# A change to a kernel

A Trainium2 kernel in Tile for eight cores. Each change is traced through the code before it is run; then its result is given, and at the end why.

## The inputs

From the reference program:

~~~python
kernel_name = 'mk_macaron_d1_jaxref_r2_a7ff87'
~~~

The reference program's inputs, by name, type and shape, before any split over the cores:

~~~text
L0_attn_x: bfloat16 [1, 4096, 1024]
L0_attn_W_in: bfloat16 [2048, 1024]
L0_attn_conv_w: bfloat16 [1024, 4]
L0_attn_conv_b: bfloat16 [1024]
L0_attn_W_xproj: bfloat16 [96, 1024]
L0_attn_W_dt: bfloat16 [1024, 64]
L0_attn_b_dt: bfloat16 [1024]
L0_attn_A_log: bfloat16 [1024, 16]
L0_attn_Dskip: bfloat16 [1024]
L0_attn_W_out: bfloat16 [1024, 1024]
L0_ffn_weight: bfloat16 [1024, 1024]
L0_ffn_bias: bfloat16 [1024]
~~~

## The kernel

This version passes the check below. Parts that the changes do not touch are left out, as marked.

~~~python
from contextlib import ExitStack
import concourse.bass as bass
import concourse.tile as tile
from concourse import mybir
from concourse.masks import make_identity
F32 = mybir.dt.float32
BF16 = mybir.dt.bfloat16
F16 = mybir.dt.float16
ALU = mybir.AluOpType
AF = mybir.ActivationFunctionType
AX = mybir.AxisListType
P = 128
D = 1024
KB = D // P
NST = 16
# ... lines 16 to 21 stand in the diff
    ch = ("core_a", "core_b", "hbm")
    return {
        "L0_attn_W_in": (None, ch),
        "L0_attn_W_out": (None, ch),
        "L0_ffn_weight": (None, ch),
        "L0_attn_conv_w": (ch, None),
        "L0_attn_conv_b": (ch,),
        "L0_attn_W_xproj": (None, ch),
        "L0_attn_W_dt": (ch, None),
# ... lines 31 to 34 left out
def kernel(tc, ins, outs):
    nc = tc.nc
    ins = {k: v[tuple(slice(None) for _ in v.shape)] for k, v in ins.items()}
    outs = [o[tuple(slice(None) for _ in o.shape)] for o in outs]
    pid = nc.sync.partition_id()
    x_d = ins["L0_attn_x"].rearrange("a t d -> (a t) d")
    out_d = outs[0].rearrange("a t d -> (a t) d")
    bc_d = [nc.dram_tensor(f"bc_scratch{c}", [96, CT], F16) for c in range(NCH)]
    with ExitStack() as es:
        const = es.enter_context(tc.tile_pool(name="const", bufs=1))
        work = es.enter_context(tc.tile_pool(name="work", bufs=2))
        stage = es.enter_context(tc.tile_pool(name="stage", bufs=4))
        scanp = es.enter_context(tc.tile_pool(name="scanp", bufs=3))
        bcp = es.enter_context(tc.tile_pool(name="bcp", bufs=4))
        psw = es.enter_context(tc.tile_pool(name="psw", bufs=2, space=bass.MemoryType.PSUM))
        psy = es.enter_context(tc.tile_pool(name="psy", bufs=1, space=bass.MemoryType.PSUM))
# ... lines 51 to 57 stand in the diff
        state = {"lock": None, "table": None}
        chosen = {}
        HOP = 0.2
        class Op:
            def __init__(
                self, eng, dur=0.0, deps=(), sets=None, lat=0.0, table=None, lock=None, unlock=None, dma=0.0, pre=0.0,
                post=0.0,
            ):
                self.alts = [(eng, dur, 0.0)] if isinstance(eng, str) else eng
                self.deps, self.sets, self.lat, self.table = deps, sets, lat, table
                self.lock, self.unlock, self.dma, self.pre, self.post = lock, unlock, dma, pre, post
        def Load(dma, deps=(), sets=None):
            return Op("SP", 0.4, deps=deps, sets=sets, dma=dma, pre=0.95, post=0.95)
        class Agent:
            def __init__(self, gen, prio):
                self.gen, self.prio, self.last = gen, prio, 0.0
                self.req = next(gen)
            def best(self):
                r = self.req
                t = self.last if r.deps == () else 0.0
                for d in r.deps:
                    if d not in ev:
                        return None
                    t = max(t, ev[d])
                if r.lock is not None:
                    if state["lock"] is not None:
                        return None
                    t = max(t, land.get(r.lock, 0.0))
                out = None
                for eng, dur, pen in r.alts:
                    d = dur
                    if eng == "ACT" and r.table and r.table != state["table"]:
                        d += 1.3
                    start = max(t, free[eng])
                    key = start + d + pen
                    if out is None or key < out[0]:
                        out = (key, start, d, eng)
                return out
        def run():
            while agents:
                pick = None
                for a in agents:
                    b = a.best()
                    if b is None:
                        continue
                    k = (b[1], a.prio)
                    if pick is None or k < pick[0]:
                        pick = (k, a, b)
# ... lines 106 to 113 stand in the diff
                if r.sets:
                    ev[r.sets] = a.last
                if eng == "ACT" and r.table:
                    state["table"] = r.table
                if r.lock is not None:
                    state["lock"] = a
                if r.unlock:
                    state["lock"] = None
                    land[r.unlock] = a.last
                chosen["eng"] = eng
                try:
                    a.req = next(a.gen)
                except StopIteration:
                    agents.remove(a)
        def collective(shared_outs, bodies, names, stream, dma, shared_ins=(), afters=None, gate=()):
            yield Op("POOL", 0.15, deps=gate, sets=names[0] + "sig", lock=stream, dma=0.02, pre=0.35, post=0.35)
            with tc.collective(
                replica_groups=GROUP, shared_outs=shared_outs, shared_ins=list(shared_ins), sems=len(bodies), stream=stream
            ) as cc:
                for i, (body, name) in enumerate(zip(bodies, names)):
                    deps = (names[0] + "sig",) + ((afters[i],) if afters else ())
                    yield Op(
                        "POOL", 0.12, deps=deps, sets=name, dma=dma[i] if isinstance(dma, tuple) else dma, pre=0.35, post=0.2,
                        unlock=stream if i == len(bodies) - 1 else None,
                    )
                    body(cc, cc.sems[i])
        def send_op(out, in_, **kw):
            def body(cc, sem):
# ... lines 142 to 152 stand in the diff
                afters=afters, gate=gate,
            )
        wfn = bcp.tile([P, KB, P], BF16, name="wfn", tag="cc")
        xt = [stage.tile([P, D], BF16, name="xt") for _ in range(NCH)]
        winn = bcp.tile([P, 2 * KB, P], BF16, name="winn", tag="bb")
        won = bcp.tile([P, KB, P], BF16, name="won", tag="cc")
        w_in = ins["L0_attn_W_in"].rearrange("(b p) i -> p b i", p=P)
        nc.sync.dma_start(wfn[:], ins["L0_ffn_weight"].rearrange("(b p) i -> p b i", p=P))
        nc.sync.dma_start(xt[0][:], x_d[bass.ds(pid * P, P), :])
        nc.sync.dma_start(winn[:, 0:KB, :], w_in[:, 0:KB, :])
        def load_col(name, key, w=1):
            raw = const.tile([P, w], BF16, name=name + "_r")
            src = ins[key]
# ... lines 166 to 170 left out
        for name, key, w in (
            ("cw", "L0_attn_conv_w", 4), ("cb", "L0_attn_conv_b", 1), ("bdt", "L0_attn_b_dt", 1),
            ("alog", "L0_attn_A_log", NST), ("dsk", "L0_attn_Dskip", 1),
        ):
# ... lines 175 to 179 left out
        biasr = const.tile([P, D], BF16, name="biasr")
        nc.gpsimd.memset(biasr[:], 0.0)
        nc.sync.dma_start(biasr[0:1, :], ins["L0_ffn_bias"].unsqueeze(0))
        ident = const.tile([P, P], BF16, name="ident")
# ... lines 184 to 186 left out
        mhalf = const.tile([P, 1], F32, name="mhalf")
# ... lines 188 to 190 left out
        e0 = const.tile([P, P], BF16, name="e0")
# ... lines 192 to 196 left out
        amat = const.tile([P, NST], F32, name="amat")
        cdiag = const.tile([P, 4, P], BF16, name="cdiag")
        ddiag = const.tile([P, P], BF16, name="ddiag")
        cw, cb, bdt, alog, dsk = (cols[k][1] for k in ("cw", "cb", "bdt", "alog", "dsk"))
        wfT = const.tile([P, KB, D], BF16, name="wfT")
        winu = const.tile([P, KB, D], BF16, name="winu")
        winz = const.tile([P, KB, D], BF16, name="winz")
        woutT = const.tile([P, KB, D], BF16, name="woutT")
# ... lines 205 to 208 left out
        sh = const.tile([P, 1], F32, name="sh")
        wsh = {
            "f": work.tile([P, D], BF16, name="wshf", tag="x2", bufs=2),
            "u": work.tile([P, D], BF16, name="wshu", tag="xnTc", bufs=1),
            "z": work.tile([P, D], BF16, name="wshz", tag="yT", bufs=1),
            "o": work.tile([P, D], BF16, name="wsho", tag="yr", bufs=1),
        }
        def scale_chain():
            yield Op("DVE", 0.65, deps=("wfn",), sets="acc0")
            nc.vector.tensor_reduce(
                acc[:, 0:1], wfn[:, 0:4, :], axis=AX.XY, op=ALU.add, apply_absolute_value=True
            )
            yield Op("ACT", 0.6, deps=("wfn",), sets="acc1")
            junk = work.tile([P, 512], BF16, name="junk", tag="uT", bufs=1)
            nc.scalar.activation(
                junk[:], wfn[:, 4:8, :].rearrange("p b i -> p (b i)"), AF.Abs, accum_out=acc[:, 1:2]
            )
        def late_loads():
            yield Load(1.46, deps=("tot",), sets="winzn")
            nc.sync.dma_start(winn[:, KB:, :], w_in[:, KB:, :])
            yield Load(0.8, sets="xt1")
            nc.sync.dma_start(xt[1][:], x_d[bass.ds(pid * P + CT, P), :])
            yield Op("DVE", 0.15, deps=("a0x1n",))
            for t in (won[:, 0, 0:1], xt[2][:, 0:1], xt[3][:, 0:1]):
                nc.vector.memset(t, 0.0)
# ... lines 234 to 241 stand in the diff
            for j in range(KB):
                nc.tensor.transpose(pt[:, j, :], src[:, j, :], ident[:])
            w = KB // nev
            for h in range(nev):
                yield Op("ACT", 0.9 / nev + 0.05, deps=(sets + "pt",), sets=sets + (str(h) if nev > 1 else ""))
                nc.scalar.copy(
                    wsh[key][:, h * w * P : (h + 1) * w * P],
                    pt[:, h * w : (h + 1) * w, :].rearrange("p b i -> p (b i)"),
                )
        def ternarise():
            yield Op("PE", 0.25, deps=("accs",))
            accp = bank("pc")
# ... lines 254 to 256 left out
            yield Op("DVE", 0.6, sets="tot")
            nc.vector.tensor_reduce(sh[:], accp[:, :16], axis=AX.X, op=ALU.add)
            nc.vector.tensor_scalar(nth[:], sh[:], -1.0, -0.5 * W_EPS, ALU.mult, ALU.add)
# ... lines 260 to 264 left out
            for h in range(2):
                sl = slice(h * 4, h * 4 + 4)
# ... lines 267 to 272 left out
                pt = bank("pb", (P, 4, P), BF16)
# ... lines 274 to 277 left out
        def small_consts():
# ... lines 279 to 283 left out
            yield Op("DVE", 1.0)
            nc.vector.tensor_scalar_mul(amat[:], amat[:], -1.0)
            for k in range(4):
                nc.vector.tensor_scalar_mul(cdiag[:, k, :], ident[:], cw[:, k : k + 1])
            nc.vector.tensor_scalar_mul(ddiag[:], ident[:], dsk[:, 0:1])
            yield Op("PE", 0.3)
            pt = bank("pb", (P, P), BF16)
            nc.tensor.transpose(pt[:, :96], wxn[:], ident[:96, :96])
            pt2 = bank("pb", (P, P), BF16)
            nc.tensor.transpose(pt2[:64, :], wdn[:], ident[:])
            yield Op("ACT", 0.4, sets="consts")
            nc.scalar.copy(wxT[:], pt[:, :96])
            nc.scalar.copy(wdT[:64, :], pt2[:64, :])
        def stats_dve(halves, tag, key):
            st = work.tile([P, 2, 6], F32, name="st" + tag)
            for h in range(2):
                nc.vector.bn_stats(st[:, h, :], halves[h])
            mv = work.tile([P, 2], F32, name="mv" + tag)
# ... lines 302 to 357 stand in the diff
            sl = slice(h * 512, h * 512 + 512)
            ps = bank(tag)
            nc.tensor.matmul(ps[:], e0[:], biasr[:, sl], start=True, stop=False)
            nc.tensor.matmul(ps[:], ident[:], src[:, sl], start=False, stop=False)
            for k in range(KB):
                nc.tensor.matmul(ps[:], xnT[:, k, :], wfT[:, k, sl], start=False, stop=(k == KB - 1))
            return ps
        x1nTs, ubufs, zTs, ucs, dts, dtus, yps = {}, {}, {}, {}, {}, {}, {}
        def proj_half(w, x1nT, h, tag):
            ps = bank(tag, (P, 4, P))
            for j in range(4):
                ob = h * 4 + j
                for k in range(KB):
                    nc.tensor.matmul(
                        ps[:, j, :], w[:, k, ob * P : ob * P + P], x1nT[:, k, :], start=(k == 0), stop=(k == KB - 1)
                    )
            return ps
        ln1 = {}
        def ln1_stats():
            for c in range(NCH):
                yield Op("DVE", 1.65, deps=(f"xt{c}",), sets=f"ln1{c}")
                ln1[c] = stats_dve(halves_of(xt[c]), f"l{c}", None)
# ... lines 380 to 386 stand in the diff
            pss = [ffn_half(x1, xnT, 0, "pa")]
            yield Op("PE", 2.9, deps=(k + "xn", "wfT1"), sets=k + "f1")
            pss.append(ffn_half(x1, xnT, 1, "pa"))
            x1nT = yield from evac_norm(
                pss, (k + "f0", k + "f1"), x1, "x1nT", None, F16, True, "x1nT", k + "x1n", "pa"
            )
            x1nTs[c] = x1nT
            uT = work.tile([P, KB, P], F16, name="uT", bufs=1)
            yield Op("PE", 2.6, deps=(k + "x1n", "winu"), sets=k + "u0")
# ... lines 396 to 410 stand in the diff
            yield Op("PE", 2.6, deps=gate + ("winz",) + ((f"c{c - 2}yg",) if c >= 2 else ()), sets=k + "0")
            zps[c] = [proj_half(winz, x1nTs[c], 0, "pa")]
            yield Op("PE", 2.6, sets=k + "1")
            zps[c].append(proj_half(winz, x1nTs[c], 1, "pa"))
            if fin:
                yield Op("ACT", 1.14, table="silu", sets=k)
                silu_z(c)
        def silu_z(c):
            zT = stage.tile([P, KB, P], F16, name="zT", bufs=2)
            zTs[c] = zT
            for h in range(2):
                nc.scalar.activation(zT[:, h * 4 : h * 4 + 4, :], zps[c][h][:], AF.Silu)
        def stage_b(c, with_z=True, gate=()):
            k = f"b{c}"
            yield Op("DVE", 0.1, deps=gate + (f"a{c}ub", "consts"))
            ub = ubufs[c]
            if c == 0:
                nc.vector.memset(ub[:, 0:16], 0.0)
            else:
                nc.vector.tensor_copy(ub[:, 0:16], ubufs[c - 1][:, CT : CT + 16])
            yield Op("PE", 2.2, sets=k + "cv")
            pcv = []
            for h in range(2):
                ps = bank("pb")
                for kk in range(4):
                    o = 13 + kk + h * 512
                    nc.tensor.matmul(ps[:], cdiag[:, kk, :], ub[:, o : o + 512], start=(kk == 0), stop=(kk == 3))
                pcv.append(ps)
            yield Op(
                "ACT", 2.3 if with_z else 1.14, table="silu", deps=(k + "cv",) + ((f"z{c}1",) if with_z else ()),
                sets=k + "silu",
            )
            uc = work.tile([P, CT], F16, name="uc")
            ucs[c] = uc
            for h in range(2):
# ... lines 446 to 461 stand in the diff
                    shd[:], pr[:], remote_sem=sem, reduce="R (S p) f -> S p f", op=ALU.add
                )
                cc.wait_inc(sem, inc, acquire=[shd[:]], acquire_for_writing=[pr[:]])
            xd = work.tile([96, CT], F16, name="xd", bufs=1)
            bcd = bc_d[c][:, :]
            pat = "R p f -> S (R p) f"
            yield from collective(
# ... lines 469 to 475 stand in the diff
            for h in range(2):
                ps = bank("pb")
                nc.tensor.matmul(ps[:], wdT[:], xd[:, h * 512 : h * 512 + 512], start=True, stop=True)
                pds.append(ps)
            yield Op(
                "ACT", 1.14, table="softplus", deps=(k + "pd",) + ((f"da{(c - 1) * NST - 1}",) if c >= 2 else ()),
                sets=k + "dt",
            )
            dt = work.tile([P, CT], F32, name="dt")
            dts[c] = dt
            for h in range(2):
                nc.scalar.activation(dt[:, h * 512 : h * 512 + 512], pds[h][:], AF.Softplus, bias=bdt[:, 0:1])
            yield Op(
                "DVE", 1.14, deps=(k + "dt",) + ((f"b_{(c - 1) * NST - 1}",) if c >= 2 else ()), sets=k + "dtu"
            )
# ... lines 491 to 532 stand in the diff
                for i in range(np_):
                    yield Op(
                        "PE", 5.8 / np_, deps=(k + "xn",) + ((k + f"e{i - 2}",) if i >= 2 else ()), sets=k + f"f{i}"
                    )
# ... lines 537 to 661 stand in the diff
        def start_of(c):
            return (f"s{c * NST}",)
        ev.update(start=0.0, wfn=3.5, xt0=4.4, winun=6.0, cols=7.5)
        free["DMA"] = 6.0
        az = seq(
            stage_a(0), stage_a(1, gate=("b0cv",)), stage_z(0, True), stage_a(2, gate=start_of(0)), stage_z(1, True),
            stage_a(3, gate=start_of(1)), stage_z(2, True), stage_z(3, True),
        )
        bch = seq(
            stage_b(0, False), stage_b(1, False, gate=("b0dtu",)), stage_b(2, False, gate=("y0",)),
            stage_b(3, False, gate=(f"y{NST}",)),
        )
        scale_ag = allgather([accs[:]], [acc[:]], ["accs"], "w", 0.05, afters=["acc1"], gate=("start",))
        wag = allgather(
            [wfT[:, :, 0:512], wfT[:, :, 512:], winu[:], winz[:]],
            [wsh["f"][:, 0:512], wsh["f"][:, 512:], wsh["u"][:], wsh["z"][:]],
            ["wfT0", "wfT1", "winu", "winz"], "w2", (2.95, 2.95, 5.85, 5.85),
            afters=["wshf0", "wshf1", "wshu", "wshz"],
# ... lines 680 to 686 stand in the diff
            (transposed(winn[:, 0:KB, :], "u", "pa", "wshu", ("winun",)), 1),
            (
                seq(
                    transposed(winn[:, KB:, :], "z", "pc", "wshz", ("winzn", "sh")),
                    transposed(won, "o", "pc", "wsho", ("won", "wshz")),
                ),
                3,
            ),
        ):
            agents.append(Agent(gen, prio))
        run()
~~~

## The check

Each version is built for the chip and then run in the instruction-level simulator with its race detector on. The run must end, and the outputs must be finite and agree with the reference within bounds. A version can fail by a data race, a semaphore race, a deadlock, NaN or inf, wrong values, a read of memory that it has not written, or a refusal by the build. The simulator fills memory that was never written with NaN and refuses most reads of bytes that still belong to an earlier tile. Tile gives a tile its slot at its first write; tiles of one tag take their slots in the order in which the code first writes them, while other ready work may be reordered; a deadlock over slots is found when the kernel is built.

## Change 1, to the kernel above

~~~diff
--- before.py
+++ after.py
@@ -16,6 +16,8 @@
 NCH = 4
 CT = 1024
 GROUP = [list(range(8))]
+SEGS = ((0, 0, CT), (1, 0, CT), (2, 0, CT), (3, 0, 512), (3, 512, 512))
+NSEG = len(SEGS)
 LN_EPS = 1e-5
 W_EPS = 1e-10
 def input_shard_spec():
@@ -51,7 +53,7 @@
         es.enter_context(tc.manual_schedule())
         def bank(tag, shape=(P, 512), dtp=F32):
             return psw.tile(list(shape), dtp, name="ps_" + tag, tag=tag)
-        free = {"PE": 0.0, "ACT": 0.0, "DVE": 0.0, "POOL": 0.0, "SP": 0.0, "DMA": 0.0}
+        free = {"PE": 0.0, "ACT": 0.0, "DVE": 0.0, "POOL": 0.0, "SP": 0.0, "DMA": 0.0, "X": 0.0}
         ev = {}
         land = {}
         agents = []
@@ -106,8 +108,10 @@
                 assert pick is not None, [a.req.deps for a in agents]
                 _, a, (_, start, d, eng) = pick
                 r = a.req
-                free[eng] = start + d
-                a.last = start + d + r.lat + HOP
+                a.last = start + d + r.lat
+                if eng != "X":
+                    free[eng] = start + d
+                    a.last += HOP
                 if r.dma:
                     free["DMA"] = max(start + d + r.pre, free["DMA"]) + r.dma
                     a.last = free["DMA"] + r.post + HOP
@@ -142,11 +146,8 @@
                 inc = cc.remote_dma_broadcast_einops(out, in_, remote_sem=sem, **kw)
                 cc.wait_inc(sem, inc, acquire=[out])
             return body
-        def a2a(out, in_, name, stream, after=None):
-            return collective(
-                [out], [send_op(out, in_, rearrange="R P S F -> S P R F")], [name], stream, 0.75,
-                afters=[after] if after else None, gate=(after,) if after else (),
-            )
+        def a2a(out, in_, name, stream, after, gate, dma=0.75, pat="R P S F -> S P R F"):
+            return collective([out], [send_op(out, in_, rearrange=pat)], [name], stream, dma, afters=[after], gate=gate)
         def allgather(outs_, ins_, names, stream, dma, afters=None, gate=()):
             return collective(
                 outs_, [send_op(o, i, repeat="R P F -> S P R F") for o, i in zip(outs_, ins_)], names, stream, dma,
@@ -234,8 +235,16 @@
             yield Load(1.46, sets="won")
             nc.sync.dma_start(won[:], ins["L0_attn_W_out"].rearrange("(b p) i -> p b i", p=P))
             for c in range(2, NCH):
-                yield Load(0.8, sets=f"xt{c}")
-                nc.sync.dma_start(xt[c][:], x_d[bass.ds(pid * P + c * CT, P), :])
+                yield Load(0.8 if c < NCH - 1 else 1.2, sets=f"xt{c}")
+                if c < NCH - 1:
+                    nc.sync.dma_start(xt[c][:], x_d[bass.ds(pid * P + c * CT, P), :])
+                else:
+                    for cs, lo, w in SEGS:
+                        if cs == c:
+                            t = w // 8
+                            nc.sync.dma_start(
+                                xt[c][lo // 8 : lo // 8 + t, :], x_d[bass.ds(pid * t + c * CT + lo, t), :]
+                            )
         def transposed(src, key, tag, sets, deps, nev=1):
             yield Op("PE", 0.9, deps=deps, sets=sets + "pt")
             pt = bank(tag, (P, KB, P), BF16)
@@ -302,56 +311,58 @@
             nc.vector.bn_aggr(mv[:], st[:])
             rs = work.tile([P, 1], F32, name="rs" + tag)
             nc.vector.tensor_scalar(rs[:], mv[:, 1:2], LN_EPS, None, ALU.add)
-            return mv[:, 0:1], rs, 1.0
-        def stats_sums(sq, tag):
-            sm = work.tile([P, 2], F32, name="sm" + tag)
-            nc.vector.tensor_tensor(sm[:], sq[:, 0:2], sq[:, 2:4], ALU.add)
-            nsq = work.tile([P, 1], F32, name="nsq" + tag)
-            nc.vector.tensor_scalar(nsq[:], sm[:, 0:1], -1.0 / (D * D), sm[:, 0:1], ALU.mult, ALU.mult)
-            rs = work.tile([P, 1], F32, name="rs" + tag)
-            nc.vector.scalar_tensor_tensor(rs[:], sm[:, 1:2], LN_EPS, nsq[:], ALU.add, ALU.add)
+            return mv[:, 0:1], rs[:], 1.0
+        def stats_sums(sq, tag, rows):
+            sm = work.tile([P, 2], F32, name="sm" + tag)[:rows, :]
+            nc.vector.tensor_tensor(sm, sq[:, 0:2], sq[:, 2:4], ALU.add)
+            nsq = work.tile([P, 1], F32, name="nsq" + tag)[:rows, :]
+            nc.vector.tensor_scalar(nsq, sm[:, 0:1], -1.0 / (D * D), sm[:, 0:1], ALU.mult, ALU.mult)
+            rs = work.tile([P, 1], F32, name="rs" + tag)[:rows, :]
+            nc.vector.scalar_tensor_tensor(rs, sm[:, 1:2], LN_EPS, nsq, ALU.add, ALU.add)
             return sm[:, 0:1], rs, 1.0 / D
-        def normalise(halves, mean, rs, mdiv, scale_ap, name, dtp, tag, key, xn=None):
+        def normalise(halves, mean, rs, mdiv, scale_ap, name, dtp, tag, key, xn=None, rows=P):
             yield Op("POOL", 0.5, sets=key + "p")
-            nc.gpsimd.tensor_tensor(rs[:], rs[:], mhalf[:], ALU.pow)
+            nc.gpsimd.tensor_tensor(rs, rs, mhalf[:rows, :], ALU.pow)
             yield Op("DVE", 0.5, deps=(key + "p",) + (("sh",) if scale_ap is not None else ()))
             if scale_ap is not None:
-                nc.vector.tensor_scalar(rs[:], rs[:], scale_ap, None, ALU.mult)
-            nm = work.tile([P, 1], F32, name="nm" + tag)
-            nc.vector.tensor_scalar(nm[:], mean, -mdiv, rs[:], ALU.mult, ALU.mult)
+                nc.vector.tensor_scalar(rs, rs, scale_ap[:rows, :], None, ALU.mult)
+            nm = work.tile([P, 1], F32, name="nm" + tag)[:rows, :]
+            nc.vector.tensor_scalar(nm, mean, -mdiv, rs, ALU.mult, ALU.mult)
             if xn is None:
-                xn = work.tile([P, D], dtp, name="xn" + tag, bufs=1)
+                xn = work.tile([P, D], dtp, name="xn" + tag, bufs=1)[:rows, :]
             yield Op([("ACT", 1.33, 0.0), ("DVE", 1.44 if dtp == F16 else 0.7, 1.0)])
             for h in range(2):
                 dst = xn[:, h * 512 : h * 512 + 512]
                 if chosen["eng"] == "ACT":
-                    nc.scalar.activation(dst, halves[h], AF.Identity, bias=nm[:], scale=rs[:])
+                    nc.scalar.activation(dst, halves[h], AF.Identity, bias=nm, scale=rs)
                 else:
-                    nc.vector.tensor_scalar(dst, halves[h], rs[:], nm[:], ALU.mult, ALU.add)
+                    nc.vector.tensor_scalar(dst, halves[h], rs, nm, ALU.mult, ALU.add)
             yield Op("PE", 0.7)
             pt = bank(tag, (P, KB, P), dtp)
             idt = ident if dtp == BF16 else ident16
             for j in range(KB):
-                nc.tensor.transpose(pt[:, j, :], xn[:, j * P : j * P + P], idt[:])
-            yield Op("ACT", 0.9, sets=key)
+                nc.tensor.transpose(pt[:, j, :rows], xn[:, j * P : j * P + P], idt[:rows, :rows])
+            yield Op("ACT", 0.9 if rows == P else 0.5, sets=key)
             xnT = work.tile([P, KB, P], dtp, name=name, bufs=2 if name == "x1nT" else 1)
-            nc.scalar.copy(xnT[:], pt[:])
+            nc.scalar.copy(xnT[:, :, :rows], pt[:, :, :rows])
             return xnT
-        def evac_norm(pss, evs, dst, name, scale_ap, dtp, src_psum, tag, key, ptag):
-            sq = work.tile([P, 4], F32, name="sq" + ptag)
-            xn = work.tile([P, D], dtp, name="xn" + ptag, bufs=1)
+        def evac_norm(pss, evs, dst, name, scale_ap, dtp, src_psum, tag, key, ptag, rows=P):
+            sq = work.tile([P, 4], F32, name="sq" + ptag)[:rows, :]
+            xn = work.tile([P, D], dtp, name="xn" + ptag, bufs=1)[:rows, :]
+            dst = dst[:rows, :]
+            pss = [p[:rows, :] for p in pss]
             for h in range(2):
                 sl = slice(h * 512, h * 512 + 512)
                 yield Op("ACT", 0.5, deps=(evs[h],), sets=key + f"s{h}")
-                nc.scalar.activation(dst[:, sl], pss[h][:], AF.Copy, accum_out=sq[:, 2 * h : 2 * h + 1])
+                nc.scalar.activation(dst[:, sl], pss[h], AF.Copy, accum_out=sq[:, 2 * h : 2 * h + 1])
                 yield Op("ACT", 0.5, sets=key + f"q{h}")
                 nc.scalar.activation(
-                    xn[:, sl], pss[h][:], AF.Square, scale=1.0 / 32.0, accum_out=sq[:, 2 * h + 1 : 2 * h + 2]
+                    xn[:, sl], pss[h], AF.Square, scale=1.0 / 32.0, accum_out=sq[:, 2 * h + 1 : 2 * h + 2]
                 )
             yield Op("DVE", 0.6, deps=(key + "s1", key + "q1"))
-            mean, rs, mdiv = stats_sums(sq, ptag)
-            halves = [p[:] for p in pss] if src_psum else halves_of(dst)
-            return (yield from normalise(halves, mean, rs, mdiv, scale_ap, name, dtp, ptag, key, xn))
+            mean, rs, mdiv = stats_sums(sq, ptag, rows)
+            halves = pss if src_psum else halves_of(dst)
+            return (yield from normalise(halves, mean, rs, mdiv, scale_ap, name, dtp, ptag, key, xn, rows))
         def halves_of(t):
             return [t[:, 0:512], t[:, 512:1024]]
         def ffn_half(src, xnT, h, tag):
@@ -380,7 +391,7 @@
         def stage_a(c, gate=()):
             k = f"a{c}"
             x1 = xt[c]
-            yield Op("POOL", 0.0, deps=gate + (f"ln1{c}",))
+            yield Op("X", 0.0, deps=gate + (f"ln1{c}",))
             mean, rs, mdiv = ln1[c]
             xnT = yield from normalise(halves_of(x1), mean, rs, mdiv, sh[:, 0:1], "xnTa", BF16, "pa", k + "xn")
             yield Op("PE", 2.9, deps=(k + "xn", "wfT0"), sets=k + "f0")
@@ -396,15 +407,34 @@
             p0 = proj_half(winu, x1nT, 0, "pa")
             yield Op("PE", 2.6, deps=(k + "x1n",), sets=k + "u1")
             p1 = proj_half(winu, x1nT, 1, "pa")
-            yield Op("ACT", 0.5, deps=(k + "u0",))
-            nc.scalar.copy(uT[:, 0:4, :], p0[:])
-            yield Op("ACT", 0.5, deps=(k + "u1",), sets=k + "u")
-            nc.scalar.copy(uT[:, 4:8, :], p1[:])
+            def evac():
+                yield Op("ACT", 0.5, deps=(k + "u0",))
+                nc.scalar.copy(uT[:, 0:4, :], p0[:])
+                yield Op("ACT", 0.5, deps=(k + "u1",), sets=k + "u")
+                nc.scalar.copy(uT[:, 4:8, :], p1[:])
+            agents.append(Agent(evac(), 2))
             if c >= 2:
-                yield Op("POOL", 0.0, deps=(k + "u", f"b{c - 1}cv"))
+                yield Op("X", 0.0, deps=(k + "u1", f"b{c - 1}cv"))
             ub = work.tile([P, 16 + CT], F16, name="ub")
             ubufs[c] = ub
-            yield from a2a(ub[:, 16:].rearrange("p (r f) -> p r f", r=8), uT[:], k + "ub", "ub", after=k + "u")
+            segs = [s for s in SEGS if s[0] == c]
+            if len(segs) == 1:
+                yield from a2a(
+                    ub[:, 16:].rearrange("p (r f) -> p r f", r=8), uT[:], k + "ub", "ub", k + "u", (k + "u1",)
+                )
+            else:
+                outs_, bodies = [], []
+                for _, lo, w in segs:
+                    t = w // 8
+                    o = ub[:, 16 + lo : 16 + lo + w].rearrange("p (r f) -> p r f", r=8)
+                    outs_.append(o)
+                    bodies.append(
+                        send_op(o, uT[:, :, lo // 8 : lo // 8 + t], rearrange="R P S F -> S P R F")
+                    )
+                names = [k + f"ub_{i}" for i in range(len(segs) - 1)] + [k + "ub"]
+                yield from collective(
+                    outs_, bodies, names, "ub", 0.5, afters=[k + "u"] * len(segs), gate=(k + "u1",)
+                )
         zps = {}
         def stage_z(c, fin, gate=()):
             k = f"z{c}"
@@ -446,16 +476,18 @@
                 nc.scalar.activation(uc[:, h * 512 : h * 512 + 512], pcv[h][:], AF.Silu, bias=cb[:, 0:1])
             if with_z:
                 silu_z(c)
-            yield Op("PE", 0.6)
+            yield Op("PE", 0.6, sets=k + "px")
             pxs = []
             for h in range(2):
                 ps = bank("pb")
                 nc.tensor.matmul(ps[:96, :], wxT[:], uc[:, h * 512 : h * 512 + 512], start=True, stop=True)
                 pxs.append(ps)
-            yield Op("ACT", 1.0, sets=k + "pr")
             pr = work.tile([96, CT], F16, name="pr", bufs=1)
-            for h in range(2):
-                nc.scalar.copy(pr[:, h * 512 : h * 512 + 512], pxs[h][:96, :])
+            def evac():
+                yield Op("ACT", 1.0, deps=(k + "px",), sets=k + "pr")
+                for h in range(2):
+                    nc.scalar.copy(pr[:, h * 512 : h * 512 + 512], pxs[h][:96, :])
+            agents.append(Agent(evac(), 0))
             shd = work.tile([12, CT], F16, name="shd", bufs=1)
             def rs_body(cc, sem):
                 inc = cc.remote_dma_broadcast_einops(
@@ -469,7 +501,7 @@
                 [shd[:], xd[:], bcd],
                 [rs_body, send_op(xd[:], shd[:], repeat=pat), send_op(bcd, shd[:], repeat=pat)],
                 [k + "rs", k + "agx", k + "ag"], "rs", (1.1, 0.55, 0.55), shared_ins=[pr[:]],
-                afters=[k + "pr", k + "rs", k + "rs"],
+                afters=[k + "pr", k + "rs", k + "rs"], gate=(k + "pr",),
             )
             yield Op("PE", 0.6, deps=(k + "agx",), sets=k + "pd")
             pds = []
@@ -491,42 +523,51 @@
             dtu = work.tile([P, CT], BF16, name="dtu")
             nc.vector.tensor_tensor(dtu[:], uc[:], dt[:], ALU.mult)
             dtus[c] = dtu
-        def stage_c(c):
-            k = f"c{c}"
-            yield Op("ACT", 1.0, deps=(f"y{c * NST + NST - 1}",), sets=k + "y")
-            py = yps[c]
+        def stage_c(g):
+            c, lo, w_seg = SEGS[g]
+            k = f"c{g}"
+            T, t0 = w_seg // 8, lo // 8
             yT = work.tile([P, CT], BF16, name="yT", tag="yT", bufs=1)
-            for h in range(2):
-                nc.scalar.copy(yT[:, h * 512 : h * 512 + 512], py[:, h * 512 : h * 512 + 512])
-            yr = work.tile([P, 8, P], BF16, name="yr", tag="yr", bufs=1)
-            yield from a2a(yr[:], yT[:].rearrange("p (s f) -> p s f", s=8), k + "a2a", "yr")
-            yield Op("DVE", 0.7, deps=(k + "a2a", f"z{c}"), sets=k + "yg")
-            nc.vector.tensor_tensor(yr[:], yr[:], zTs[c][:], ALU.mult)
+            def evac():
+                yield Op("ACT", w_seg / 1024.0, deps=(f"y{g * NST + NST - 1}",), sets=k + "y")
+                for o in range(0, w_seg, 512):
+                    nc.scalar.copy(yT[:, o : o + 512], yps[g][:, lo + o : lo + o + 512])
+            yield Op("X", 0.0, deps=(f"s{g * NST + NST - 1}",) + ((f"c{g - 1}yg",) if g else ()))
+            agents.append(Agent(evac(), 1))
+            yr = work.tile([P, 8, P], BF16, name="yr", tag="yr", bufs=1)[:, :, :T]
+            yield from a2a(
+                yr, yT[:, :w_seg].rearrange("p (s f) -> p s f", s=8), k + "a2a", "yr", k + "y",
+                (f"s{g * NST + NST - 1}",) + ((f"c{g - 1}o1",) if g else ()),
+                dma=0.75 if T == P else 0.5,
+            )
+            yield Op("DVE", 0.7 if T == P else 0.4, deps=(k + "a2a", f"z{c}"), sets=k + "yg")
+            nc.vector.tensor_tensor(yr, yr, zTs[c][:, :, t0 : t0 + T], ALU.mult)
             pss = []
             for h in range(2):
                 sl = slice(h * 512, h * 512 + 512)
                 yield Op(
-                    "PE", 2.7, deps=(k + "yg", "woutT") + ((f"c{c - 2}g3",) if c >= 2 else ()), sets=k + f"o{h}"
+                    "PE", 2.7, deps=(k + "yg", "woutT") + ((f"c{g - 2}g3",) if g >= 2 else ())
+                    + ((f"c{g - 1}e3",) if g else ()), sets=k + f"o{h}",
                 )
                 ps = bank("pc")
-                nc.tensor.matmul(ps[:], ident[:], xt[c][:, sl], start=True, stop=False)
+                nc.tensor.matmul(ps[:T, :], ident[:, t0 : t0 + T], xt[c][:, sl], start=True, stop=False)
                 for kk in range(KB):
-                    nc.tensor.matmul(ps[:], yr[:, kk, :], woutT[:, kk, sl], start=False, stop=(kk == KB - 1))
+                    nc.tensor.matmul(ps[:T, :], yr[:, kk, :], woutT[:, kk, sl], start=False, stop=(kk == KB - 1))
                 pss.append(ps)
-            x2 = work.tile([P, D], BF16, name="x2", tag="x2", bufs=2)
+            x2 = work.tile([P, D], BF16, name="x2", tag="x2", bufs=2)[:T, :]
             xnT = yield from evac_norm(
-                pss, (k + "o0", k + "o1"), x2, "xnTc", sh[:, 0:1], BF16, False, "xnTc", k + "xn", "pc"
-            )
-            last = c == NCH - 1
+                pss, (k + "o0", k + "o1"), x2, "xnTc", sh[:, 0:1], BF16, False, "xnTc", k + "xn", "pc", T
+            )
+            last = g == NSEG - 1
             np_ = 4
             w = D // np_
             def ffn_part(i):
                 sl = slice(i * w, i * w + w)
-                ps = bank("pc")
-                nc.tensor.matmul(ps[:, :w], e0[:], biasr[:, sl], start=True, stop=False)
-                nc.tensor.matmul(ps[:, :w], ident[:], x2[:, sl], start=False, stop=False)
+                ps = bank("pc")[:T, :w]
+                nc.tensor.matmul(ps, e0[:, :T], biasr[:, sl], start=True, stop=False)
+                nc.tensor.matmul(ps, ident[:T, :T], x2[:, sl], start=False, stop=False)
                 for kk in range(KB):
-                    nc.tensor.matmul(ps[:, :w], xnT[:, kk, :], wfT[:, kk, sl], start=False, stop=(kk == KB - 1))
+                    nc.tensor.matmul(ps, xnT[:, kk, :T], wfT[:, kk, sl], start=False, stop=(kk == KB - 1))
                 return ps
             def chain():
                 pf = {}
@@ -537,125 +578,151 @@
                     pf[i] = ffn_part(i)
                     if i >= 1:
                         yield Op("ACT", 1.0 / np_ + 0.1, deps=(k + f"f{i - 1}",), sets=k + f"e{i - 1}")
-                        nc.scalar.copy(x2[:, (i - 1) * w : i * w], pf[i - 1][:, :w])
+                        nc.scalar.copy(x2[:, (i - 1) * w : i * w], pf[i - 1])
                 yield Op("ACT", 1.0 / np_ + 0.1, deps=(k + f"f{np_ - 1}",), sets=k + f"e{np_ - 1}")
-                nc.scalar.copy(x2[:, D - w : D], pf[np_ - 1][:, :w])
+                nc.scalar.copy(x2[:, D - w : D], pf[np_ - 1])
             def store(i, og):
+                base = c * CT + lo
                 nc.sync.dma_start(
-                    out_d[c * CT : c * CT + CT, i * w : i * w + w].rearrange("(r p) f -> p r f", p=P), og[:]
+                    out_d[base : base + w_seg, i * w : i * w + w].rearrange("(r p) f -> p r f", p=T), og
                 )
             if last:
-                ogs = [bcp.tile([P, 8, w], BF16, name="ogl", tag="bb" if i % 2 else "cc") for i in range(np_)]
+                ogs = [
+                    bcp.tile([P, 8, w], BF16, name="ogl", tag="bb" if i % 2 else "cc")[:T, :, :] for i in range(np_)
+                ]
                 agents.append(Agent(chain(), 1))
                 names = [k + f"g{i}" for i in range(np_)]
                 ag = allgather(
-                    [o[:] for o in ogs], [x2[:, i * w : i * w + w] for i in range(np_)], names, "og", 1.5,
+                    ogs, [x2[:, i * w : i * w + w] for i in range(np_)], names, "og", 1.5 * T / P,
                     afters=[k + f"e{i}" for i in range(np_)], gate=(k + "xn",),
                 )
                 def stores():
                     for i in range(np_):
-                        yield Load(1.6, deps=(names[i],))
+                        yield Load(1.6 * T / P, deps=(names[i],))
                         store(i, ogs[i])
                 agents.append(Agent(stores(), 1))
                 yield from ag
             else:
                 def outputs():
                     for i in range(0, np_, 2):
-                        prev = f"c{c}st{i - 1}" if i else (f"c{c - 1}st{np_ - 1}" if c else None)
-                        yield Op("POOL", 0.0, deps=(k + f"e{i + 1}",) + ((prev,) if prev else ()))
-                        ogs = [work.tile([P, 8, w], BF16, name="og", bufs=2) for _ in range(2)]
+                        prev = f"c{g}st{i - 1}" if i else (f"c{g - 1}st{np_ - 1}" if g else None)
+                        yield Op("X", 0.0, deps=(k + f"e{i + 1}",) + ((prev,) if prev else ()))
+                        ogs = [work.tile([P, 8, w], BF16, name="og", bufs=2)[:T, :, :] for _ in range(2)]
                         yield from allgather(
-                            [og[:] for og in ogs], [x2[:, j * w : j * w + w] for j in (i, i + 1)],
-                            [k + f"g{i}", k + f"g{i + 1}"], "og", 1.5, afters=[k + f"e{i}", k + f"e{i + 1}"],
+                            ogs, [x2[:, j * w : j * w + w] for j in (i, i + 1)],
+                            [k + f"g{i}", k + f"g{i + 1}"], "og", 1.5 * T / P, afters=[k + f"e{i}", k + f"e{i + 1}"],
                             gate=(k + f"e{i + 1}",),
                         )
                         for j in range(2):
-                            yield Load(1.6, deps=(k + f"g{i + j}",), sets=k + f"st{i + j}")
+                            yield Load(1.6 * T / P, deps=(k + f"g{i + j}",), sets=k + f"st{i + j}")
                             store(i + j, ogs[j])
                 agents.append(Agent(chain(), 1))
                 agents.append(Agent(outputs(), 1))
         bbs, ccs, das, bs, hcs, hhs, hstate = {}, {}, {}, {}, {}, {}, {}
-        NG = NCH * NST
+        NG = NSEG * NST
+        NDA, NB, NHH, NHC = 4, 4, 3, 3
+        def unit(g):
+            c, lo, w = SEGS[g // NST]
+            return c, g % NST, slice(lo, lo + w), w
+        groups, group_of = [], {}
+        for sg, (_, _, w_) in enumerate(SEGS):
+            per = 2 * CT // w_
+            for n_ in range(0, NST, per):
+                for m_ in range(per):
+                    group_of[sg * NST + n_ + m_] = (len(groups), m_)
+                groups.append((sg, n_, per))
         def loads_agent():
-            for q in range(NG // 2):
-                c, n = q // 8, q % 8 * 2
+            for q, (sg, n, per) in enumerate(groups):
+                c, lo, w = SEGS[sg]
                 deps = (f"b{c}ag",)
-                ahead = (f"s{2 * q - 5}",) if q >= 3 else ()
-                yield Load(1.6, deps=deps + ahead + ((f"b_{2 * q - 7}",) if q >= 4 else ()), sets=f"bb{q}")
-                bb = bcp.tile([P, 2, CT], F16, name="bb", tag="bb")
-                nc.sync.dma_start(bb[:], bc_d[c][64 + n : 66 + n, :].partition_broadcast(P))
-                bbs[q] = bb
-                yield Load(1.6, deps=deps + ahead + ((f"hc{2 * q - 7}",) if q >= 4 else ()), sets=f"cc{q}")
-                cc = bcp.tile([P, 2, CT], F16, name="cc", tag="cc")
-                nc.sync.dma_start(cc[:], bc_d[c][80 + n : 82 + n, :].partition_broadcast(P))
-                ccs[q] = cc
-        NDA, NB, NHH, NHC = 4, 4, 3, 3
+                old = groups[q - 4] if q >= 4 else None
+                last_use = old[0] * NST + old[1] + old[2] - 1 if old else None
+                ahead = (f"s{sg * NST + n - 5}",) if q >= 3 else ()
+                for rows, name, tag, use, store in ((64, "bb", "bb", "b_", bbs), (80, "cc", "cc", "hc", ccs)):
+                    yield Load(1.6, deps=deps + ahead + ((f"{use}{last_use}",) if old else ()), sets=f"{name}{q}")
+                    t = bcp.tile([P, 2 * CT], F16, name=name, tag=tag)[:].rearrange("p (m w) -> p m w", w=w)
+                    nc.sync.dma_start(t, bc_d[c][rows + n : rows + n + per, lo : lo + w].partition_broadcast(P))
+                    store[q] = t
         def da_agent():
             for g in range(NG):
-                c, n = g // NST, g % NST
+                c, n, sl, w = unit(g)
                 yield Op(
-                    "ACT", 1.04, deps=(f"b{c}dt",) + ((f"s{g - NDA}",) if g >= NDA else ()), table="exp", sets=f"da{g}"
-                )
-                da = scanp.tile([P, CT], F32, name="da", bufs=NDA)
-                nc.scalar.activation(da[:], dts[c][:], AF.Exp, scale=amat[:, n : n + 1])
+                    "ACT", 0.2 + 0.84 * w / CT, deps=(f"b{c}dt",) + ((f"s{g - NDA}",) if g >= NDA else ()),
+                    table="exp", sets=f"da{g}",
+                )
+                da = scanp.tile([P, CT], F32, name="da", bufs=NDA)[:, :w]
+                nc.scalar.activation(da, dts[c][:, sl], AF.Exp, scale=amat[:, n : n + 1])
                 das[g] = da
         def b_agent():
             for g in range(NG):
-                c, n = g // NST, g % NST
+                c, n, sl, w = unit(g)
+                q, m = group_of[g]
                 yield Op(
-                    [("POOL", 2.13, 0.0), ("DVE", 0.6, 2.0)],
-                    deps=(f"b{c}dtu", f"bb{g // 2}") + ((f"s{g - NB}",) if g >= NB else ()), sets=f"b_{g}",
+                    [("POOL", 0.05 + 2.08 * w / CT, 0.0), ("DVE", 0.07 + 0.53 * w / CT, 2.0 * w / CT)],
+                    deps=(f"b{c}dtu", f"bb{q}") + ((f"s{g - NB}",) if g >= NB else ()), sets=f"b_{g}",
                 )
                 eng = nc.gpsimd if chosen["eng"] == "POOL" else nc.vector
-                b = scanp.tile([P, CT], BF16, name="b", bufs=NB)
-                eng.tensor_tensor(b[:], dtus[c][:], bbs[g // 2][:, n % 2, :], ALU.mult)
+                b = scanp.tile([P, CT], BF16, name="b", bufs=NB)[:, :w]
+                eng.tensor_tensor(b, dtus[c][:, sl], bbs[q][:, m, :], ALU.mult)
                 bs[g] = b
         def s_agent():
             for g in range(NG):
-                c, n = g // NST, g % NST
+                c, n, sl, w = unit(g)
+                sg = g // NST
                 yield Op(
-                    "DVE", 2.26, deps=(f"da{g}", f"b_{g}")
+                    "DVE", 0.13 + 2.13 * w / CT, deps=(f"da{g}", f"b_{g}")
                     + ((f"hc{g - NHH}",) if g >= NHH else ())
                     + ((f"hs{min(g - NHH, NG - NST - 1)}",) if g >= NHH else ())
                     + ((f"hs{g - NST}",) if g >= NST else ()),
                     sets=f"s{g}",
                 )
-                if n == 0 and c < NCH - 1:
-                    hstate[c] = work.tile([P, NST], F32, name="hs")
-                hh = scanp.tile([P, CT], BF16, name="hh", bufs=NHH)
-                init = 0.0 if c == 0 else hstate[c - 1][:, n : n + 1]
-                nc.vector.tensor_tensor_scan(hh[:], das.pop(g)[:], bs.pop(g)[:], init, ALU.mult, ALU.add)
+                if n == 0 and sg < NSEG - 1:
+                    hstate[sg] = work.tile([P, NST], F32, name="hs")
+                hh = scanp.tile([P, CT], BF16, name="hh", bufs=NHH)[:, :w]
+                init = 0.0 if sg == 0 else hstate[sg - 1][:, n : n + 1]
+                nc.vector.tensor_tensor_scan(hh, das.pop(g), bs.pop(g), init, ALU.mult, ALU.add)
                 hcs[g] = hh
                 hhs[g] = hh
         def hs_agent():
             for g in range(NG - NST):
-                c, n = g // NST, g % NST
+                c, n, sl, w = unit(g)
                 yield Op("ACT", 0.15, deps=(f"s{g}",), sets=f"hs{g}")
-                nc.scalar.copy(hstate[c][:, n : n + 1], hhs.pop(g)[:, CT - 1 : CT])
+                nc.scalar.copy(hstate[g // NST][:, n : n + 1], hhs.pop(g)[:, w - 1 : w])
         def hc_agent():
             for g in range(NG):
-                c, n = g // NST, g % NST
+                c, n, sl, w = unit(g)
+                q, m = group_of[g]
                 yield Op(
-                    "POOL", 2.08, deps=(f"s{g}", f"cc{g // 2}") + ((f"y{g - NHC}",) if g >= NHC else ()), sets=f"hc{g}"
+                    "POOL", 2.08 * w / CT, deps=(f"s{g}", f"cc{q}") + ((f"y{g - NHC}",) if g >= NHC else ()),
+                    sets=f"hc{g}",
                 )
                 hh = hcs[g]
-                hc = scanp.tile([P, CT], BF16, name="hc", bufs=NHC)
-                nc.gpsimd.tensor_tensor(hc[:], hh[:], ccs[g // 2][:, n % 2, :], ALU.mult)
+                hc = scanp.tile([P, CT], BF16, name="hc", bufs=NHC)[:, :w]
+                nc.gpsimd.tensor_tensor(hc, hh, ccs[q][:, m, :], ALU.mult)
                 hcs[g] = hc
         def y_agent():
             for g in range(NG):
-                c, n = g // NST, g % NST
-                yield Op("PE", 0.6, deps=(f"hc{g}",) + ((f"c{c - 1}y",) if n == 0 and c else ()), sets=f"y{g}")
+                c, n, sl, w = unit(g)
+                sg = g // NST
+                yield Op(
+                    "PE", 0.6 * w / CT,
+                    deps=(f"hc{g}",) + ((f"c{sg - 1}y",) if n == 0 and sg and sl.start == 0 else ()), sets=f"y{g}",
+                )
                 if n == 0:
-                    py = psy.tile([P, CT], F32, name="py")
-                    yps[c] = py
-                    for h in range(2):
-                        sl = slice(h * 512, h * 512 + 512)
-                        nc.tensor.matmul(py[:, sl], ddiag[:], ucs[c][:, sl], start=True, stop=False)
+                    if sl.start == 0:
+                        py = psy.tile([P, CT], F32, name="py")
+                    else:
+                        py = yps[sg - 1]
+                    yps[sg] = py
+                    for o in range(sl.start, sl.stop, 512):
+                        so = slice(o, o + 512)
+                        nc.tensor.matmul(py[:, so], ddiag[:], ucs[c][:, so], start=True, stop=False)
                 hc = hcs.pop(g)
-                for h in range(2):
-                    sl = slice(h * 512, h * 512 + 512)
-                    nc.tensor.matmul(yps[c][:, sl], ident[:], hc[:, sl], start=False, stop=(n == NST - 1))
+                for o in range(0, w, 512):
+                    so = slice(sl.start + o, sl.start + o + 512)
+                    nc.tensor.matmul(
+                        yps[sg][:, so], ident[:], hc[:, o : o + 512], start=False, stop=(n == NST - 1)
+                    )
         def seq(*gens):
             for g in gens:
                 yield from g
@@ -680,7 +747,7 @@
         )
         wag_o = allgather([woutT[:]], [wsh["o"][:]], ["woutT"], "w2", 5.85, afters=["wsho"], gate=("a1ub", "wsho"))
         for gen, prio in (
-            (bch, 0), (seq(*(stage_c(c) for c in range(NCH))), 1), (az, 2), (s_agent(), 3), (hc_agent(), 4),
+            (bch, 0), (seq(*(stage_c(g) for g in range(NSEG))), 1), (az, 2), (s_agent(), 3), (hc_agent(), 4),
             (b_agent(), 5), (da_agent(), 6), (y_agent(), 7), (loads_agent(), 8), (seq(scale_ag, wag, wag_o), -1),
             (seq(scale_chain(), ternarise(), small_consts()), -2), (late_loads(), 3), (ln1_stats(), 2),
             (hs_agent(), -3),
~~~

### Trace

1. Hunks in order.
   - `SEGS`/`NSEG` split chunk 3 into two 512-token segments. An "X" pseudo engine is added, without `HOP`.
   - `a2a` takes an explicit gate. `xt[3]` is loaded by two 64-row DMAs.
   - `stats_sums`, `normalise` and `evac_norm` gain `rows`.
   - `stage_a` moves the `uT` evacuation to an agent, and `ub` of chunk 3 is sent by two bodies.
   - `stage_b` moves the `pr` evacuation to an agent.
   - `stage_c` runs per segment (tags yT, yr, x2, pc, og, bb, cc).
   - The scan agents run per segment, over `groups`, hs, py, da, b, hh and hc.

2. Token layout of chunk 3. Segment 3 has lo=0, t=64, so rows 0..63 hold tokens 3072+pid*64+p. Segment 4 has lo=512, so rows 64..127 hold 3584+pid*64+p. Is `ub` filled consistently? `uT[:, :, 0:64]` goes to `ub[:, 16:528]` viewed as r=8, f=64, so column r*64+f is local token r*64+f. The second body sends `uT[:, :, 64:128]` to `ub[:, 528:1040]`, local token 512+r*64+f. Both agree with the rows. On the way back, `yT[:, :512]` viewed as (s=8, f=64) gives rank s its own 64 tokens, and the store maps (r p) with p=64 from base 3072+lo. The token map closes.

3. The residual and gate in segment 4 have t0=64, T=64. `ident[:, 64:128]` as lhsT selects rows 64..127 of `xt[3]` into `ps[:64]`; the contraction covers 128 loaded rows. `zTs[c][:, :, 64:128]` has the shape of `yr[:, :, :64]`. The ring `zT` bufs=2 puts chunk 3 over chunk 1, and z3 waits for `c1yg`; segment 1 is still chunk 1. No mismatch here.

4. Half-row operands. `xn` is [64,1024]; each transpose takes [64,128] with `ident[:64,:64]` into `pt[:, j, :64]`, and only `[:, :, :rows]` is copied. Later matmuls read `xnT[:, kk, :64]`, so no unwritten byte is read. Scalars `rs`, `nm`, `mhalf[:rows]` and `scale_ap[:rows]` all start at partition 0. In `ffn_part`, `ident[:T, :T]` has K=64 between K=128 matmuls in one bank. Are these different row tiles that could write one bank together? The K=64 tile starts at row 0 and shares its rows with the K=128 ones, and the Trainium skill's TensorE page states that matmuls start and complete in program order, with overlap coming from distinct row groups. No distinct groups exist here.

5. PSUM for y. `psw` has 3 tags x 2 banks = 6 and `py` is 4 KiB = 2 banks, 8 in all, as before. Segment 3 writes `py[:, 0:512]` (first bank). Segment 4 keeps `py = yps[sg - 1]` and starts at 512 (second bank) with `start=True`, clearing only that bank, as the PSUM page says of the zero region. The ACT read of columns 0..511 for segment 3 can run beside segment 4's matmuls, in another bank. At segment 0 of chunk 3, y48 waits on `c2y`. For g=4, `yps[g][:, 512:1024]` is evacuated after y79.

6. State carry. hstate is made for sg 0..3, and hs copies column w-1: 1023 for segments 0..2, 511 for segment 3. s64 uses `hstate[3][:, 0:1]` and depends on hs48. hs g runs to 63, and the s dependency is `min(g-3, 63)`. Two hs slots: hstate[2] is first written after s32, and hstate[0] was last read by s31. Values carry over correctly.

7. Groups. Segments 0..2 give 8 groups of 2 (q 0..23); segments 3 and 4 give 4 of 4 (24..31). Each tile is per*w = 2048 columns. Can a load wait on a scan that needs it? q=3 waits s1. q=24 waits s43 and b_41 (group 20 ends at 2*16+9=41). q=28 waits s59, whose B comes from group 26. q=31 waits s71 (group 29) and b_63. Each needed group precedes. The cc loads use hc with the same indices. The source is rows 64+n..+per for bb and 80+n..+per for cc, columns lo..lo+w, shape [128, per, w] as `t`. No cycle.

8. The global lock. `c{g}a2a` now takes it at s(16g+15) and its body waits for `c{g}y`. Does y need a collective? y15 needs hc15 and cc7, whose data follow `b0ag`; s15 has already passed. y63 and y79 need only loads, Pool and PE. `a{c}ub` holds it from u1 until `u`, which needs ACT copies from the new agent. The rs collective takes it after `pr`. The last `og` gather holds it from `c4xn` until e3, and `chain` needs no lock; unsent outputs of segment 3 simply follow. The lock is always released.

9. Slots, with each old accessor traced before the new first write. yT: `evac` is appended after `c{g-1}yg`, so the previous send is traced. yr: gated by `c{g-1}o1`, its last reader. x2: o waits for `c{g-2}g3`, which exists for g=2..4 from `outputs` of 0..2. pc: o waits for `c{g-1}e3`, so both banks are read. pa: p0 and p1 are read before the body that needs `u`. pb: px is read at `pr`, before pd. uT, pr and ub (with `b{c-1}cv`) keep their bounds. The wsho tile in tag yr has its reader in `wag_o`, gated by `a1ub`; s15 comes after sixteen scans that follow b0, so the expected trace order is kept, though this rests on modelled times.

10. Agents. A new Agent runs its generator only to its first yield; `p0`, `p1`, `uT`, `pr`, `pxs` and `yT` are bound before that. X has `free["X"]` = 0 and emits nothing. `rs` is now an AP from both statistics functions, and `pss` are sliced APs. `store` in `loads_agent` is a local dict and does not touch the function in `stage_c`.

11. Two views of `ub` in one collective use two semaphores, as `wfT` does with its two halves. `yr[:, :, :64]` is strided by 128 elements, which einops on [P,8,64] expresses. `ogs` of 64 partitions receive x2 of 64 partitions. Tile sizes and bufs do not grow, so no space sum is needed.

12. No fault was found. The riskiest new access is the early ready signal for `yr`, which lets peers write it; it is closed by the `c{g-1}o1` gate. The remaining doubt lies in schedule times and in the builder's handling of partial tiles. The forecast is a pass.

Verdict before the run: it passes the check (chance of passing: 82 in 100).

### Result

The version passed the check.

## Why change 1 passed

A near version failed with a data race:

~~~text
concourse.bass_interp.WorkerRaceCondition: Worker process crashed during simulation: 1 (exit code 1), 2 (exit code 1), 3 (exit code 1), 4 (exit code 1), 5 (exit code 1), 6 (exit code 1), 7 (exit code 1), 8 (exit code 1)
Worker 1 raised bass_rust.RaceCondition: Multi-core race on pr_490: prior op issued by core 0, current op issued by core 3 (detected on core 0)
READ(pr_490) without proper synchronization with prior op WRITE(pr_490) which is core 0 Activation instruction #25, but this READ is only synchronized with core 0 Activation instructions through #20.
[cut]
~~~

From that version to this one:

~~~diff
--- before.py
+++ after.py
@@ -502,5 +502,5 @@
                 [rs_body, send_op(xd[:], shd[:], repeat=pat), send_op(bcd, shd[:], repeat=pat)],
                 [k + "rs", k + "agx", k + "ag"], "rs", (1.1, 0.55, 0.55), shared_ins=[pr[:]],
-                afters=[k + "pr", k + "rs", k + "rs"], gate=(k + "silu",),
+                afters=[k + "pr", k + "rs", k + "rs"], gate=(k + "pr",),
             )
             yield Op("PE", 0.6, deps=(k + "agx",), sets=k + "pd")
~~~

The easiest place to break is `pr`. The change moves its two `nc.scalar.copy` writes out of `stage_b`'s straight line into a separate agent, `evac()`, which the list scheduler may issue later than the collective that shares it. `rs_body` uses `reduce=`, which is a read: each core pulls its slice from all eight cores' `pr`. What tells the peers that `pr` is filled is the ready signal issued on entering `tc.collective(... shared_ins=[pr[:]])`, and that signal covers only writes already issued.

In the kernel before the change, the inline `yield Op("ACT", 1.0, sets=k + "pr")` and its copies came first by program text. Here `gate=(k + "pr",)` replaces that, holding back the Op before the `with`.

The near version gated on `k + "silu"`. Its message says core 3's READ of `pr_490` is ordered only through core 0's Activation #20, while the WRITE is #25; that write is one of the `evac()` copies, since they are the only Activation writes to `pr` in the code shown. `afters[0]`, also `k + "pr"`, was present in both versions: it delays this core's own pull and says nothing to peers about this core's `pr`. The deciding rule comes from the code together with the settled meaning of `reduce=`, and the message confirms it. `uT` and `yT` may be written after their signals because they are local push sources, not shared.

On a chip. No chip run of this version is shown, and a pass in the simulator leaves that open.

The trace in hindsight. The forecast was right. Step 8 came closest to the deciding line with "The rs collective takes it after `pr`", but used it only for the lock; no step said that peers read `pr` on the strength of that signal, so the main risk was met without being closed as a race. Step 12 instead named the signal for `yr`, where `seq` already issues segment g-1's matmuls before segment g starts. Step 9 rested on modelled times for the `wsho` tile in tag yr, and step 12 left open schedule times and partial tiles; the pass settles both for the simulator.

To carry over. When writes to a buffer listed in `shared_ins` move to a separately scheduled agent, check that the collective's entry signal, not only the body that pulls from it, is held until those writes are issued.
